# Graph edge convolution with normalization, segment maximum and residual addition

A Trainium2 kernel in raw Bass, and a series of changes to it. Each change is traced through the code, then its result is given.

The first phase normalizes batches of four row tiles of `x_sb`, applies Relu, transposes them and multiplies them by two weight matrices; the sync engine stores the results in `q_table` and `p_table`. The second phase walks the edges in groups of 512 with four slots: the pool engine gathers `q_table` rows, the tensor engine spreads a window of `p_table` over the edges through a one-hot matmul and applies the second layer, and the vector engine runs a segmented maximum scan and adds the selected columns to `outT`. Groups whose first and last destinations lie 128 nodes or more apart send the pool engine into a slower branch that scatters from `ST` to `wide_out`. The last phase transposes `outT` and adds it to `x_sb`. Each engine runs its own software-pipelined program, and named semaphores order every hand-over between engines and DMAs.

## The inputs

The reference program's inputs, by name, type and shape:

~~~text
x: float32 [6250, 128]
src: int32 [100000]
dst: int32 [100000]
L0_gnn_W1: float32 [256, 128]
L0_gnn_b1: float32 [128]
L0_gnn_W2: float32 [128, 128]
L0_gnn_b2: float32 [128]
~~~

## The kernel

This version passes the check below.

~~~python
from contextlib import ExitStack
import concourse.bass as bass
from concourse import mybir
def gnn_kernel(nc, x, src, dst, w1, b1, w2, b2, out):
    f32, bf16, i32 = mybir.dt.float32, mybir.dt.bfloat16, mybir.dt.int32
    ALU, ACT, AX = mybir.AluOpType, mybir.ActivationFunctionType, mybir.AxisListType
    N, F = x.shape
    E = src.shape[0]
    P = 128
    GE = 512
    GT_ = GE // P
    U = 4
    RE = U * GE
    R = -(-E // RE)
    NG = R * U
    E_FULL = (R - 1) * RE
    E_TAIL = E - E_FULL
    NT = -(-N // P)
    N_FULL = (NT - 1) * P
    N_TAIL = N - N_FULL
    BT = 4
    NB = -(-NT // BT)
    assert NT == (NB - 1) * BT + 1 and (NB - 1) % 2 == 0 and 0 < E_TAIL < RE and N_TAIL > 0
    NPAD = (NT + 1) * P
    NO_NODE = N
    WIDE_OFF = 1024.0
    NO_SCATTER = 20000.0
    PENALTY = -3.0e38
    EPS = 1e-5
    LAG = 4
    q_table = nc.dram_tensor("q_table", (N, F), f32, kind="Internal").ap()
    p_table = nc.dram_tensor("p_table", (NPAD, F), f32, kind="Internal").ap()
    rows_dram = nc.dram_tensor("rows_dram", (R, U * 2 * GE), bf16, kind="Internal").ap()
    p_index = nc.dram_tensor("p_index", (R, RE), i32, kind="Internal").ap()
    s_index = nc.dram_tensor("s_index", (R, RE), i32, kind="Internal").ap()
    wide_out = nc.dram_tensor("wide_out", (NT * P, F), f32, kind="Internal").ap()
    ctx = ExitStack()
    with ctx:
        def sb(name, shape, dt):
            return ctx.enter_context(nc.sbuf_tensor(name, shape, dt))
        def sem(name):
            return ctx.enter_context(nc.semaphore(name))
        ident = sb("ident", [P, P], f32)
        ones_row = sb("ones_row", [1, P], bf16)
        iota_part_i = sb("iota_part_i", [P, 1], i32)
        iota_part = sb("iota_part", [P, 1], f32)
        iota_free_i = sb("iota_free_i", [P, P], i32)
        iota_free1 = sb("iota_free1", [P, P], f32)
        eps_col = sb("eps_col", [P, 1], f32)
        w1_sb = sb("w1_sb", [P, 2, F], f32)
        w1_diff = sb("w1_diff", [P, F], f32)
        w2_sb = sb("w2_sb", [P, F], f32)
        b1_col = sb("b1_col", [P, 1], f32)
        b2_col = sb("b2_col", [P, 1], f32)
        zeros = sb("zeros", [P, F], f32)
        x_sb = sb("x_sb", [P, NT, F], f32)
        stats = sb("stats", [P, 2, BT, 6], f32)
        mean_var = sb("mean_var", [P, 2, BT, 2], f32)
        std = sb("std", [P, 2, BT], f32)
        rstd = sb("rstd", [P, 2, BT], f32)
        neg_mean = sb("neg_mean", [P, 2, BT], f32)
        h_sb = sb("h_sb", [P, 2, BT, F], f32)
        hT_sb = sb("hT_sb", [P, 2, BT, P], f32)
        p_rows = sb("p_rows", [P, 2, BT, F], f32)
        q_rows = sb("q_rows", [P, 2, BT, F], f32)
        outT = sb("outT", [P, NPAD], f32)
        outT_block = sb("outT_block", [P, 2, BT * P], f32)
        src_row = sb("src_row", [R, RE], i32)
        src_row_f = sb("src_row_f", [R, RE], f32)
        dst_row = sb("dst_row", [R, U, GE], i32)
        dst_next = sb("dst_next", [R, U, GE], i32)
        dst_before = sb("dst_before", [R, 1], i32)
        rel_i = sb("rel_i", [R, U, GE], i32)
        last = sb("last", [R, RE], f32)
        wide = sb("wide", [R, U], f32)
        wide_off = sb("wide_off", [R, U], f32)
        rel_last = sb("rel_last", [R, RE], f32)
        start = sb("start", [R, RE], f32)
        rowpack = sb("rowpack", [R, U, 2, GE], bf16)
        base_row = sb("base_row", [1, NG], i32)
        end_row = sb("end_row", [1, NG], i32)
        wide_row = sb("wide_row", [1, NG], f32)
        any_wide_i = sb("any_wide_i", [1, 1], i32)
        src_col = sb("src_col", [P, R, U * GT_], i32)
        rel_last_col = sb("rel_last_col", [P, R, U * GT_], f32)
        idx = sb("idx", [P, U, GT_], i32)
        G = sb("G", [P, U, GT_, F], f32)
        p_win = sb("p_win", [P, U, F], f32)
        rowbuf = sb("rowbuf", [1, U, 2, GE], bf16)
        onehot = sb("onehot", [P, 2, GE], f32)
        px_sb = sb("px_sb", [P, 2, GE], f32)
        H = sb("H", [P, 2, GE], f32)
        M = sb("M", [P, 2, GE], f32)
        S = sb("S", [P, 2, GE], f32)
        L = sb("L", [P, 2, GT_, P], f32)
        ST = sb("ST", [P, U, GT_, F], f32)
        idx_p = sb("idx_p", [P, U, GT_], i32)
        idx_s = sb("idx_s", [P, U, GT_], i32)
        bank = [ctx.enter_context(nc.psum_tensor(f"bank{i}", [P, GE], f32)) for i in range(8)]
        hT_ps, p_ps, q_ps = bank[0:2], bank[2:4], bank[4:6]
        col_ps = bank[6:8]
        GT_ps, PX_ps, rel_ps, pen_ps, M_ps, ST_ps, sel_ps = bank[0:7]
        fin_ps = bank[0:2]
        S_ = {n: sem(n) for n in """
            dve_init pool_init ident_ready weights_in wdiff_ready
            src_in dst_in dstn_in before_in before_main edges_memset base_in bias_in
            x_first x_rest x_tail
            stats_done mv_done sqrt_done rstd_done nm_done relu_done transp_done hT_done pq_done q_evac p_evac
            q_stored0 q_stored1 p_stored0 p_stored1 p_zero
            src_f_ready src_T src_col_ready rel_i_ready last_ready wide_ready woff_ready
            rel_row_ready rel_last_ready start_ready pen_ready rel_T rel_col_ready rows_stored anyw_ready dve_small
            idx_staged rel_done onehot_done gt_done px_done px_evac gates sum_done hidden_done m_done m_evac
            pen_done scan_done st_done st_evac L_done sel_done acc_done
            released wide_merged fin_copied fin_T fin_added out_stored outT_zero
            slow_v slow_store slow_idx slow_gather slow_scatter slow_zero
            """.split()}
        gathered = [sem(f"gathered{c}") for c in range(U)]
        win_in = [sem(f"win_in{c}") for c in range(U)]
        row_in = [sem(f"row_in{c}") for c in range(U)]
        def wait(eng, name, value, least):
            if least > 0:
                eng.wait_ge(S_[name] if isinstance(name, str) else name, value)
        def gate(eng):
            eng.sem_inc(S_["gates"], 1)
        T_FIRST, T_BODY, T_END = 6, NB - 1, NB + 3
        X_FIRST = 4
        G_FIRST, G_BODY, G_END = U, NG, NG + 3
        def tiles_of(least):
            return 1 if least == NB - 1 else BT
        block = ctx.enter_context(nc.Block())
        @block.sync
        def _(sp):
            sp.wait_ge(S_["edges_memset"], 5)
            src_full = src[0:E_FULL].rearrange("(r e) -> r e", e=RE)
            src_tail = src[E_FULL:E].rearrange("(r e) -> r e", r=1)
            sp.dma_start(src_row[0:R - 1, :], src_full).then_inc(S_["src_in"], 16)
            sp.dma_start(src_row[R - 1:R, 0:E_TAIL], src_tail).then_inc(S_["src_in"], 16)
            tiles = x[0:N_FULL, :].rearrange("(t p) f -> p t f", p=P)
            half = X_FIRST * BT
            sp.dma_start(x_sb[:, 0:half, :], tiles[:, 0:half, :]).then_inc(S_["x_first"], 16)
            sp.dma_start(w1_sb[:, :, :], w1.rearrange("(a k) f -> k a f", a=2)).then_inc(S_["weights_in"], 16)
            sp.dma_start(x_sb[:, half:NT - 1, :], tiles[:, half:NT - 1, :]).then_inc(S_["x_rest"], 16)
            sp.dma_start(x_sb[0:N_TAIL, NT - 1, :], x[N_FULL:N, :]).then_inc(S_["x_tail"], 16)
            dst_full = dst[0:E_FULL].rearrange("(r e) -> r e", e=RE)
            dst_tail = dst[E_FULL:E].rearrange("(r e) -> r e", r=1)
            dst_flat = dst_row[:, :, :].rearrange("r u e -> r (u e)")
            sp.dma_start(dst_flat[0:R - 1, :], dst_full).then_inc(S_["dst_in"], 16)
            sp.dma_start(dst_flat[R - 1:R, 0:E_TAIL], dst_tail).then_inc(S_["dst_in"], 16)
            next_flat = dst_next[:, :, :].rearrange("r u e -> r (u e)")
            sp.dma_start(next_flat[0:R - 1, :], dst[1:E_FULL + 1].rearrange("(r e) -> r e", e=RE)).then_inc(S_["dstn_in"], 16)
            sp.dma_start(next_flat[R - 1:R, 0:E_TAIL - 1],
                         dst[E_FULL + 1:E].rearrange("(r e) -> r e", r=1)).then_inc(S_["dstn_in"], 16)
            sp.dma_start(w2_sb[:, :], w2).then_inc(S_["bias_in"], 16)
            sp.dma_start(b1_col[:, :], b1.rearrange("(k a) -> k a", a=1)).then_inc(S_["bias_in"], 16)
            sp.dma_start(b2_col[:, :], b2.rearrange("(k a) -> k a", a=1)).then_inc(S_["bias_in"], 16)
            with nc.allow_non_contiguous_dma(reason="one number of each group or row"):
                sp.dma_start(dst_before[1:R, :], bass.AP(dst.tensor, RE - 1, [[RE, R - 1], [1, 1]])).then_inc(S_["before_in"], 16)
                sp.dma_start(base_row[:, :], bass.AP(dst.tensor, 0, [[GE * NG, 1], [GE, NG]])).then_inc(S_["base_in"], 16)
                sp.dma_start(end_row[:, 0:NG - 1], bass.AP(dst.tensor, GE - 1, [[GE * NG, 1], [GE, NG - 1]])).then_inc(S_["base_in"], 16)
            sp.wait_ge(S_["pool_init"], 1)
            sp.dma_start(p_table[N:N_FULL + P, :], zeros[0:P - N_TAIL, :]).then_inc(S_["p_zero"], 16)
            sp.dma_start(p_table[N_FULL + P:NPAD, :], zeros[:, :]).then_inc(S_["p_zero"], 16)
            def store_tables(b, par):
                rows = (b * BT) * P if isinstance(b, int) else b * (BT * P)
                sp.wait_ge(S_["q_evac"], b + 1)
                sp.dma_start(q_table[bass.ds(rows, BT * P), :].rearrange("(t p) f -> p t f", p=P),
                             q_rows[:, par, :, :]).then_inc(S_[f"q_stored{par}"], 16)
                sp.wait_ge(S_["p_evac"], b + 1)
                sp.dma_start(p_table[bass.ds(rows, BT * P), :].rearrange("(t p) f -> p t f", p=P),
                             p_rows[:, par, :, :]).then_inc(S_[f"p_stored{par}"], 16)
            with sp.Fori(0, (NB - 1) // 2) as i:
                for par in range(2):
                    store_tables(i * 2 + par, par)
            sp.wait_ge(S_["q_evac"], NB)
            sp.dma_start(q_table[N_FULL:N, :], q_rows[0:N_TAIL, 0, 0, :]).then_inc(S_["q_stored0"], 16)
            sp.wait_ge(S_["p_evac"], NB)
            sp.dma_start(p_table[N_FULL:N, :], p_rows[0:N_TAIL, 0, 0, :]).then_inc(S_["p_stored0"], 16)
            sp.wait_ge(S_["rel_row_ready"], 1)
            sp.wait_ge(S_["pen_ready"], 1)
            sp.dma_start(rows_dram[:, :], rowpack[:, :, :, :].rearrange("r u a e -> r (u a e)")).then_inc(S_["rows_stored"], 16)
            sp.wait_ge(S_["p_zero"], 32)
            sp.wait_ge(S_["p_stored0"], 16 * ((NB - 1) // 2 + 1))
            sp.wait_ge(S_["p_stored1"], 16 * ((NB - 1) // 2))
            sp.wait_ge(S_["base_in"], 32)
            sp.wait_ge(S_["rows_stored"], 16)
            rows_by_turn = rows_dram.rearrange("r (u c) -> r u c", u=U)
            def load_group(i, c, again):
                j = i * U + c
                if again:
                    sp.wait_ge(S_["px_done"], i * U + (c - U + 1))
                base = sp.value_load(base_row[0:1, bass.ds(j, 1)], min_val=0, max_val=N - 1)
                sp.dma_start(p_win[:, c, :], p_table[bass.ds(base, P), :]).then_inc(win_in[c], 16)
                if again:
                    sp.wait_ge(S_["pen_done"], i * U + (c - U + 1))
                sp.dma_start(rowbuf[0:1, c, :, :].rearrange("o a e -> o (a e)"),
                             rows_by_turn[bass.ds(i, 1), c, :]).then_inc(row_in[c], 16)
            for c in range(U):
                load_group(0, c, False)
            with sp.Fori(1, R) as i:
                for c in range(U):
                    load_group(i, c, True)
            out_tiles = out[0:N_FULL, :].rearrange("(t p) f -> p t f", p=P)
            with sp.Fori(0, NB - 1) as b:
                sp.wait_ge(S_["fin_added"], b + 1)
                sp.dma_start(out[bass.ds(b * (BT * P), BT * P), :].rearrange("(t p) f -> p t f", p=P),
                             x_sb[:, bass.ds(b * BT, BT), :]).then_inc(S_["out_stored"], 16)
            sp.wait_ge(S_["fin_added"], NB)
            sp.dma_start(out[N_FULL:N, :], x_sb[0:N_TAIL, NT - 1, :]).then_inc(S_["out_stored"], 16)
            sp.wait_ge(S_["out_stored"], 16 * NB)
        @block.gpsimd
        def _(pool):
            pool.memset(zeros[:, :], 0.0).then_inc(S_["pool_init"], 1)
            pool.memset(ident[:, :], 0.0).then_inc(S_["pool_init"], 1)
            pool.iota(iota_part_i[:, :], pattern=[[0, 1]], base=0, channel_multiplier=1).then_inc(S_["pool_init"], 1)
            pool.iota(iota_free_i[:, :], pattern=[[1, P]], base=1, channel_multiplier=0).then_inc(S_["pool_init"], 1)
            pool.wait_ge(S_["pool_init"], 2)
            pool.affine_select(out=ident[:, :], in_=ident[:, :], compare_op=ALU.not_equal, fill=1.0, base=0,
                               pattern=[[-1, P]], channel_multiplier=1).then_inc(S_["ident_ready"], 1)
            pool.memset(outT[:, :], 0.0).then_inc(S_["outT_zero"], 1)
            pool.wait_ge(S_["src_in"], 32)
            pool.tensor_copy(src_row_f[:, :], src_row[:, :]).then_inc(S_["src_f_ready"], 1)
            pool.wait_ge(S_["dst_in"], 32)
            pool.tensor_tensor(rel_i[:, :, :], dst_row[:, :, :], dst_row[:, :, 0:1].to_broadcast([R, U, GE]),
                               ALU.subtract).then_inc(S_["rel_i_ready"], 1)
            pool.wait_ge(S_["anyw_ready"], 1)
            any_wide = pool.value_load(any_wide_i[0:1, 0:1], min_val=0, max_val=1)
            pool.wait_ge(S_["q_stored0"], 16 * ((NB - 1) // 2 + 1))
            pool.wait_ge(S_["q_stored1"], 16 * ((NB - 1) // 2))
            def gather(i, c, again, signal):
                pool.wait_ge(S_["idx_staged"], i * U + (c + 1))
                if again:
                    pool.wait_ge(S_["gt_done"], i * U + (c - U + 1))
                gate(pool)
                for t in range(GT_):
                    pool.indirect_dma_start(G[:, c, t, :], None, q_table[:, :],
                                            bass.IndirectOffsetOnAxis(ap=idx[:, c, t:t + 1], axis=0)).then_inc(signal, 16)
            def slow_setup():
                v = [0]
                def chain(instruction):
                    v[0] += 1
                    instruction.then_inc(S_["slow_v"], 1)
                    pool.wait_ge(S_["slow_v"], v[0])
                pool.dma_start(wide_out.rearrange("(t p) f -> p t f", p=P),
                               zeros[:, :].rearrange("p (a f) -> p a f", a=1).to_broadcast([P, NT, F])).then_inc(S_["slow_zero"], 16)
                pool.wait_ge(S_["src_T"], 2)
                d, a = src_row_f, src_row
                by_group = lambda t: t[:, :].rearrange("r (u e) -> r u e", u=U)
                spread = wide[:, :].rearrange("r (u o) -> r u o", o=1).to_broadcast([R, U, GE])
                chain(pool.tensor_copy(d[:, :], dst_row[:, :, :].rearrange("r u e -> r (u e)")))
                chain(pool.tensor_scalar(d[:, :], d[:, :], -float(NO_NODE), None, ALU.add))
                chain(pool.tensor_tensor(by_group(d), by_group(d), spread, ALU.mult))
                chain(pool.tensor_scalar(a[:, :], d[:, :], float(NO_NODE), None, ALU.add))
                pool.dma_start(p_index[:, :], a[:, :]).then_inc(S_["slow_store"], 16)
                pool.wait_ge(S_["slow_store"], 16)
                chain(pool.tensor_copy(d[:, :], dst_row[:, :, :].rearrange("r u e -> r (u e)")))
                chain(pool.tensor_scalar(d[:, :], d[:, :], -NO_SCATTER, None, ALU.add))
                chain(pool.tensor_tensor(by_group(d), by_group(d), spread, ALU.mult))
                pool.wait_ge(S_["last_ready"], 1)
                chain(pool.tensor_tensor(d[:, :], d[:, :], last[:, :], ALU.mult))
                chain(pool.tensor_scalar(a[:, :], d[:, :], NO_SCATTER, None, ALU.add))
                pool.dma_start(s_index[:, :], a[:, :]).then_inc(S_["slow_store"], 16)
                pool.wait_ge(S_["slow_store"], 32)
                pool.wait_ge(S_["slow_zero"], 16)
                pool.wait_ge(S_["p_zero"], 32)
                pool.wait_ge(S_["p_stored0"], 16 * ((NB - 1) // 2 + 1))
                pool.wait_ge(S_["p_stored1"], 16 * ((NB - 1) // 2))
            p_cols = p_index.rearrange("r (u t p) -> p (r u) t", p=P, t=GT_)
            s_cols = s_index.rearrange("r (u t p) -> p (r u) t", p=P, t=GT_)
            def slow_gather(i, c, again):
                j = i * U + c
                if again:
                    pool.wait_ge(S_["slow_scatter"], (j - (U - 1)) * (16 * GT_))
                with nc.allow_non_contiguous_dma(reason="an index per partition"):
                    gate(pool)
                    pool.dma_start(idx_p[:, c, :].rearrange("p (o t) -> p o t", o=1),
                                   p_cols[:, bass.ds(j, 1), :]).then_inc(S_["slow_idx"], 16)
                    pool.wait_ge(S_["slow_idx"], (j * 2 + 1) * 16)
                    gate(pool)
                    pool.dma_start(idx_s[:, c, :].rearrange("p (o t) -> p o t", o=1),
                                   s_cols[:, bass.ds(j, 1), :]).then_inc(S_["slow_idx"], 16)
                    pool.wait_ge(S_["slow_idx"], (j * 2 + 2) * 16)
                gather(i, c, again, S_["slow_gather"])
                pool.wait_ge(S_["slow_gather"], (j + 1) * (16 * GT_))
                gate(pool)
                for t in range(GT_):
                    pool.indirect_dma_start(G[:, c, t, :], None, p_table[:, :],
                                            bass.IndirectOffsetOnAxis(ap=idx_p[:, c, t:t + 1], axis=0),
                                            compute_op=ALU.add).then_inc(gathered[c], 16)
            def slow_scatter(i, c):
                j = i * U + c
                pool.wait_ge(S_["st_evac"], j + 1)
                gate(pool)
                for t in range(GT_):
                    pool.indirect_dma_start(wide_out[:, :], bass.IndirectOffsetOnAxis(ap=idx_s[:, c, t:t + 1], axis=0),
                                            ST[:, c, t, :], None, bounds_check=N - 1, oob_is_err=False
                                            ).then_inc(S_["slow_scatter"], 16)
                pool.wait_ge(S_["slow_scatter"], (j + 1) * (16 * GT_))
                pool.sem_inc(S_["released"], 1)
            pool.sem_inc(S_["released"], U)
            with pool.If(any_wide > 0):
                slow_setup()
                for c in range(U):
                    slow_gather(0, c, False)
                with pool.Fori(1, R) as i:
                    for c in range(U):
                        slow_scatter(i - 1, c)
                        slow_gather(i, c, True)
                for c in range(U):
                    slow_scatter(R - 1, c)
                pool.dma_start(x_sb[:, :, :], wide_out.rearrange("(t p) f -> p t f", p=P),
                               accum_op=ALU.add).then_inc(S_["slow_zero"], 16)
                pool.wait_ge(S_["slow_zero"], 32)
                pool.sem_inc(S_["wide_merged"], 1)
            with pool.Else():
                pool.sem_inc(S_["released"], NG)
                for c in range(U):
                    gather(0, c, False, gathered[c])
                with pool.Fori(1, R) as i:
                    for c in range(U):
                        gather(i, c, True, gathered[c])
                pool.sem_inc(S_["wide_merged"], 1)
        @block.scalar
        def _(act):
            act.wait_ge(S_["dve_init"], 2)
            def table_step(s, lo, hi, turn):
                if hi <= NB - 1:
                    n, par = tiles_of(lo), lo % 2
                    act.wait_ge(S_["mv_done"], s + 1)
                    wait(act, "nm_done", s - 1, lo - 1)
                    act.activation(std[:, par, 0:n], mean_var[:, par, 0:n, 1], ACT.Sqrt,
                                   bias=eps_col[:, :]).then_inc(S_["sqrt_done"], 1)
                if lo >= 1 and hi - 1 <= NB - 1:
                    n, par = tiles_of(lo - 1), (lo - 1) % 2
                    act.wait_ge(S_["nm_done"], s)
                    wait(act, "transp_done", s - 2, lo - 2)
                    for t in range(n):
                        tile = (s - 1) * BT + t
                        i = act.activation(h_sb[:, par, t, :], x_sb[:, bass.ds(tile, 1), :].rearrange("p o f -> p (o f)"), ACT.Relu,
                                           bias=neg_mean[:, par, t:t + 1], scale=rstd[:, par, t:t + 1])
                    i.then_inc(S_["relu_done"], 1)
                if lo >= 2 and hi - 2 <= NB - 1:
                    n, par = tiles_of(lo - 2), (lo - 2) % 2
                    act.wait_ge(S_["transp_done"], s - 1)
                    wait(act, "pq_done", s - 3, lo - 3)
                    act.activation(hT_sb[:, par, 0:n, :].rearrange("p t n -> p (t n)"), hT_ps[par][:, 0:n * P],
                                   ACT.Copy).then_inc(S_["hT_done"], 1)
                if lo >= 3 and hi - 3 <= NB - 1:
                    n, par = tiles_of(lo - 3), (lo - 3) % 2
                    act.wait_ge(S_["pq_done"], s - 2)
                    if hi - 3 >= 2:
                        act.wait_ge(S_[f"q_stored{par}"], (turn + (lo - 3) // 2) * 16)
                    act.activation(q_rows[:, par, 0:n, :].rearrange("p t n -> p (t n)"), q_ps[par][:, 0:n * P],
                                   ACT.Copy).then_inc(S_["q_evac"], 1)
            for s in range(T_FIRST):
                table_step(s, s, s, 0)
            with act.Fori(0, (T_BODY - T_FIRST) // 2) as i:
                for c in range(2):
                    table_step(i * 2 + (T_FIRST + c), T_FIRST + c, T_BODY - 2 + c, i)
            for s in range(T_BODY, T_END):
                table_step(s, s, s, 0)
            for half in range(2):
                act.wait_ge(S_["src_T"], half + 1)
                m = 8 * half
                act.activation(src_col[:, :, m:m + 8],
                               col_ps[half][:, 0:8 * R].rearrange("p (m r) -> p r m", m=8), ACT.Copy).then_inc(S_["src_col_ready"], 1)
            act.wait_ge(S_["src_col_ready"], 2)
            act.wait_ge(S_["bias_in"], 48)
            def stage_index(j, c, k):
                r = j // U if isinstance(j, int) else k
                act.activation(idx[:, c, :].rearrange("p (o t) -> p o t", o=1),
                               src_col[:, bass.ds(r, 1), c * GT_:(c + 1) * GT_], ACT.Copy).then_inc(S_["idx_staged"], 1)
            for c in range(U):
                stage_index(c, c, None)
            def group_step(s, lo, hi, turn):
                if hi + U <= NG - 1:
                    c = lo % U
                    act.wait_ge(gathered[c], (turn + 1) * (16 * GT_))
                    stage_index(s + U, c, turn + 1)
                if lo >= 1 and hi - 1 <= NG - 1:
                    act.wait_ge(S_["sum_done"], s)
                    wait(act, "m_done", s - 2, lo - 2)
                    act.activation(H[:, (lo - 1) % 2, :], px_sb[:, (lo - 1) % 2, :], ACT.Relu).then_inc(S_["hidden_done"], 1)
                if hi <= NG - 1:
                    wait(act, "hidden_done", s - 1, lo - 1)
                    act.wait_ge(S_["px_done"], s + 1)
                    act.activation(px_sb[:, lo % 2, :], PX_ps[:, :], ACT.Identity, bias=b1_col[:, :]).then_inc(S_["px_evac"], 1)
                if lo >= 1 and hi - 1 <= NG - 1:
                    act.wait_ge(S_["m_done"], s)
                    wait(act, "scan_done", s - 2, lo - 2)
                    act.activation(M[:, (lo - 1) % 2, :], M_ps[:, :], ACT.Identity, bias=b2_col[:, :]).then_inc(S_["m_evac"], 1)
                if lo >= 2 and hi - 2 <= NG - 1:
                    act.wait_ge(S_["st_done"], s - 1)
                    act.wait_ge(S_["released"], s - 1)
                    act.activation(ST[:, (lo - 2) % U, :, :].rearrange("p t f -> p (t f)"), ST_ps[:, :],
                                   ACT.Copy).then_inc(S_["st_evac"], 1)
            for s in range(U):
                group_step(s, s, s, 0)
            with act.Fori(1, R - 1) as i:
                for c in range(U):
                    group_step(i * U + c, U + c, (R - 2) * U + c, i)
            for s in range(NG - U, G_END):
                group_step(s, s, s, R - 1)
            def fin_copy(b, par, n, again):
                if again:
                    act.wait_ge(S_["fin_T"], b - 1)
                act.activation(outT_block[:, par, 0:n * P], outT[:, bass.ds(b * (BT * P), n * P)],
                               ACT.Copy).then_inc(S_["fin_copied"], 1)
            act.wait_ge(S_["acc_done"], NG)
            fin_copy(0, 0, BT, False)
            fin_copy(1, 1, BT, False)
            with act.Fori(1, (NB - 1) // 2) as i:
                for par in range(2):
                    fin_copy(i * 2 + par, par, BT, True)
            fin_copy(NB - 1, 0, 1, True)
        @block.tensor
        def _(pe):
            pe.wait_ge(S_["ident_ready"], 1)
            pe.wait_ge(S_["wdiff_ready"], 1)
            def columns(rows, half, name):
                for m in range(8):
                    k = 8 * half + m
                    i = pe.transpose(col_ps[half][:, m * R:(m + 1) * R], rows[:, k * P:(k + 1) * P], ident[0:R, 0:R])
                i.then_inc(S_[name], 1)
            pe.wait_ge(S_["src_f_ready"], 1)
            for half in range(2):
                columns(src_row_f, half, "src_T")
            def table_step(s, lo, hi, turn):
                if lo >= 1 and hi - 1 <= NB - 1:
                    n, par = tiles_of(lo - 1), (lo - 1) % 2
                    pe.wait_ge(S_["relu_done"], s)
                    wait(pe, "hT_done", s - 2, lo - 2)
                    for t in range(n):
                        i = pe.transpose(hT_ps[par][:, t * P:(t + 1) * P], h_sb[:, par, t, :], ident[:, :])
                    i.then_inc(S_["transp_done"], 1)
                if lo >= 2 and hi - 2 <= NB - 1:
                    n, par = tiles_of(lo - 2), (lo - 2) % 2
                    pe.wait_ge(S_["hT_done"], s - 1)
                    wait(pe, "q_evac", s - 3, lo - 3)
                    wait(pe, "p_evac", s - 3, lo - 3)
                    for t in range(n):
                        pe.matmul(p_ps[par][:, t * P:(t + 1) * P], hT_sb[:, par, t, :], w1_diff[:, :], start=True, stop=True)
                        i = pe.matmul(q_ps[par][:, t * P:(t + 1) * P], hT_sb[:, par, t, :], w1_sb[:, 1, :], start=True, stop=True)
                    i.then_inc(S_["pq_done"], 1)
            for s in range(T_FIRST):
                table_step(s, s, s, 0)
            with pe.Fori(0, (T_BODY - T_FIRST) // 2) as i:
                for c in range(2):
                    table_step(i * 2 + (T_FIRST + c), T_FIRST + c, T_BODY - 2 + c, i)
            for s in range(T_BODY, T_END):
                table_step(s, s, s, 0)
            pe.wait_ge(S_["rel_last_ready"], 1)
            pe.wait_ge(S_["src_col_ready"], 2)
            for half in range(2):
                columns(rel_last, half, "rel_T")
            def broadcast_rel(c, s, lo):
                pe.matmul(rel_ps[:, :], ones_row[0:1, :], rowbuf[0:1, c, 0, :], start=True, stop=True).then_inc(S_["rel_done"], 1)
            pe.wait_ge(S_["q_evac"], NB)
            pe.wait_ge(S_["p_evac"], NB)
            pe.wait_ge(S_["rel_col_ready"], 2)
            pe.wait_ge(S_["bias_in"], 48)
            pe.wait_ge(row_in[0], 16)
            broadcast_rel(0, 0, 0)
            def group_step(s, lo, hi, turn):
                c = lo % U
                if hi <= NG - 1:
                    pe.wait_ge(gathered[c], (turn + 1) * (16 * GT_))
                    wait(pe, "sum_done", s, lo)
                    for t in range(GT_):
                        i = pe.transpose(GT_ps[:, t * P:(t + 1) * P], G[:, c, t, :], ident[:, :])
                    i.then_inc(S_["gt_done"], 1)
                    pe.wait_ge(win_in[c], (turn + 1) * 16)
                    pe.wait_ge(S_["onehot_done"], s + 1)
                    wait(pe, "px_evac", s, lo)
                    pe.matmul(PX_ps[:, :], p_win[:, c, :], onehot[:, lo % 2, :], start=True, stop=True).then_inc(S_["px_done"], 1)
                if hi + 1 <= NG - 1:
                    nxt = (lo + 1) % U
                    pe.wait_ge(row_in[nxt], (turn + 1 + (1 if nxt == 0 else 0)) * 16)
                    broadcast_rel(nxt, s + 1, lo + 1)
                if lo >= 1 and hi - 1 <= NG - 1:
                    pe.wait_ge(S_["hidden_done"], s)
                    wait(pe, "m_evac", s - 1, lo - 1)
                    pe.matmul(M_ps[:, :], w2_sb[:, :], H[:, (lo - 1) % 2, :], start=True, stop=True).then_inc(S_["m_done"], 1)
                    wait(pe, "scan_done", s - 1, lo - 1)
                    pe.matmul(pen_ps[:, :], ones_row[0:1, :], rowbuf[0:1, (lo - 1) % U, 1, :],
                              start=True, stop=True).then_inc(S_["pen_done"], 1)
                if lo >= 2 and hi - 2 <= NG - 1:
                    pe.wait_ge(S_["scan_done"], s - 1)
                    wait(pe, "st_evac", s - 2, lo - 2)
                    for t in range(GT_):
                        i = pe.transpose(ST_ps[:, t * P:(t + 1) * P], S[:, (lo - 2) % 2, t * P:(t + 1) * P], ident[:, :])
                    i.then_inc(S_["st_done"], 1)
                if lo >= 3 and hi - 3 <= NG - 1:
                    pe.wait_ge(S_["st_evac"], s - 2)
                    pe.wait_ge(S_["L_done"], s - 2)
                    wait(pe, "acc_done", s - 3, lo - 3)
                    for t in range(GT_):
                        i = pe.matmul(sel_ps[:, 0:P], ST[:, (lo - 3) % U, t, :], L[:, (lo - 3) % 2, t, :],
                                      start=(t == 0), stop=(t == GT_ - 1))
                    i.then_inc(S_["sel_done"], 1)
            for s in range(U):
                group_step(s, s, s, 0)
            with pe.Fori(1, R - 1) as i:
                for c in range(U):
                    group_step(i * U + c, U + c, (R - 2) * U + c, i)
            for s in range(NG - U, G_END):
                group_step(s, s, s, R - 1)
            def fin_transpose(b, par, n, again):
                pe.wait_ge(S_["fin_copied"], b + 1)
                if again:
                    pe.wait_ge(S_["fin_added"], b - 1)
                for t in range(n):
                    i = pe.transpose(fin_ps[par][:, t * P:(t + 1) * P], outT_block[:, par, t * P:(t + 1) * P], ident[:, :])
                i.then_inc(S_["fin_T"], 1)
            fin_transpose(0, 0, BT, False)
            fin_transpose(1, 1, BT, False)
            with pe.Fori(1, (NB - 1) // 2) as i:
                for par in range(2):
                    fin_transpose(i * 2 + par, par, BT, True)
            fin_transpose(NB - 1, 0, 1, True)
        @block.vector
        def _(dve):
            dve.memset(src_row[:, :], 0).then_inc(S_["edges_memset"], 1)
            dve.memset(dst_row[:, :, :], NO_NODE).then_inc(S_["edges_memset"], 1)
            dve.memset(dst_next[:, :, :], NO_NODE).then_inc(S_["edges_memset"], 1)
            dve.memset(dst_before[:, :], -1).then_inc(S_["edges_memset"], 1)
            dve.memset(x_sb[:, NT - 1, :], 0.0).then_inc(S_["edges_memset"], 1)
            dve.memset(eps_col[:, :], EPS).then_inc(S_["dve_init"], 1)
            dve.memset(ones_row[:, :], 1.0).then_inc(S_["dve_init"], 1)
            dve.memset(end_row[:, NG - 1:NG], NO_NODE).then_inc(S_["dve_init"], 1)
            dve.wait_ge(S_["pool_init"], 4)
            dve.tensor_copy(iota_part[:, :], iota_part_i[:, :]).then_inc(S_["dve_init"], 1)
            dve.tensor_copy(iota_free1[:, :], iota_free_i[:, :]).then_inc(S_["dve_init"], 1)
            dve.wait_ge(S_["weights_in"], 16)
            dve.tensor_tensor(w1_diff[:, :], w1_sb[:, 0, :], w1_sb[:, 1, :], ALU.subtract).then_inc(S_["wdiff_ready"], 1)
            dve.wait_ge(S_["x_first"], 16)
            def table_step(s, lo, hi, turn):
                if hi <= NB - 1:
                    n, par = tiles_of(lo), lo % 2
                    if lo == hi == X_FIRST:
                        dve.wait_ge(S_["x_rest"], 16)
                    if n == 1:
                        dve.wait_ge(S_["x_tail"], 16)
                    wait(dve, "mv_done", s - 1, lo - 1)
                    for t in range(n):
                        i = dve.bn_stats(stats[:, par, t, :], x_sb[:, bass.ds(s * BT + t, 1), :].rearrange("p o f -> p (o f)"))
                    i.then_inc(S_["stats_done"], 1)
                    wait(dve, "nm_done", s - 1, lo - 1)
                    dve.wait_ge(S_["stats_done"], s + 1)
                    gate(dve)
                    for t in range(n):
                        i = dve.bn_aggr(mean_var[:, par, t, :], stats[:, par, t, :])
                    i.then_inc(S_["mv_done"], 1)
                if lo >= 1 and hi - 1 <= NB - 1:
                    n, par = tiles_of(lo - 1), (lo - 1) % 2
                    dve.wait_ge(S_["sqrt_done"], s)
                    dve.reciprocal(rstd[:, par, 0:n], std[:, par, 0:n]).then_inc(S_["rstd_done"], 1)
                    dve.wait_ge(S_["rstd_done"], s)
                    dve.scalar_tensor_tensor(neg_mean[:, par, 0:n], mean_var[:, par, 0:n, 0], -1.0, rstd[:, par, 0:n],
                                             ALU.mult, ALU.mult).then_inc(S_["nm_done"], 1)
                if lo >= 3 and hi - 3 <= NB - 1:
                    n, par = tiles_of(lo - 3), (lo - 3) % 2
                    dve.wait_ge(S_["pq_done"], s - 2)
                    if hi - 3 >= 2:
                        dve.wait_ge(S_[f"p_stored{par}"], (turn + (lo - 3) // 2) * 16)
                    dve.tensor_copy(p_rows[:, par, 0:n, :].rearrange("p t n -> p (t n)"), p_ps[par][:, 0:n * P]
                                    ).then_inc(S_["p_evac"], 1)
            for s in range(T_FIRST):
                table_step(s, s, s, 0)
            with dve.Fori(0, (T_BODY - T_FIRST) // 2) as i:
                for c in range(2):
                    table_step(i * 2 + (T_FIRST + c), T_FIRST + c, T_BODY - 2 + c, i)
            for s in range(T_BODY, T_END):
                table_step(s, s, s, 0)
            dve.wait_ge(S_["base_in"], 32)
            dve.wait_ge(S_["dve_init"], 5)
            dve.tensor_tensor(wide_row[:, :], end_row[:, :], base_row[:, :], ALU.subtract).then_inc(S_["dve_small"], 1)
            dve.wait_ge(S_["dve_small"], 1)
            dve.tensor_scalar(end_row[:, :], wide_row[:, :], float(P) - 0.5, None, ALU.is_ge).then_inc(S_["dve_small"], 1)
            dve.wait_ge(S_["dve_small"], 2)
            dve.reduce_max(any_wide_i[:, :], end_row[:, :], AX.X).then_inc(S_["anyw_ready"], 1)
            dve.wait_ge(S_["rel_i_ready"], 1)
            dve.tensor_scalar(wide[:, :], rel_i[:, :, GE - 1], float(P) - 0.5, None, ALU.is_ge).then_inc(S_["wide_ready"], 1)
            dve.wait_ge(S_["wide_ready"], 1)
            dve.tensor_scalar(wide_off[:, :], wide[:, :], WIDE_OFF, None, ALU.mult).then_inc(S_["woff_ready"], 1)
            dve.wait_ge(S_["woff_ready"], 1)
            dve.tensor_tensor(rowpack[:, :, 0, :], rel_i[:, :, :],
                              wide_off[:, :].rearrange("r (u o) -> r u o", o=1).to_broadcast([R, U, GE]),
                              ALU.add).then_inc(S_["rel_row_ready"], 1)
            dve.wait_ge(S_["dst_in"], 32)
            dve.wait_ge(S_["dstn_in"], 32)
            dve.tensor_tensor(last[:, :].rearrange("r (u e) -> r u e", u=U), dst_row[:, :, :], dst_next[:, :, :],
                              ALU.not_equal).then_inc(S_["last_ready"], 1)
            dve.wait_ge(S_["before_in"], 16)
            dve.tensor_tensor(start[:, 0:1], dst_row[:, 0, 0:1], dst_before[:, :], ALU.not_equal).then_inc(S_["start_ready"], 1)
            dve.wait_ge(S_["last_ready"], 1)
            dve.tensor_scalar(rowpack[:, 0, 1, 1:GE], last[:, 0:GE - 1], PENALTY, None, ALU.mult)
            dve.tensor_scalar(rowpack[:, 1:U, 1, :], last[:, GE - 1:RE - 1].rearrange("r (u e) -> r u e", u=U - 1),
                              PENALTY, None, ALU.mult)
            dve.wait_ge(S_["start_ready"], 1)
            dve.tensor_scalar(rowpack[:, 0, 1, 0:1], start[:, 0:1], PENALTY, None, ALU.mult).then_inc(S_["pen_ready"], 1)
            dve.wait_ge(S_["rel_row_ready"], 1)
            dve.scalar_tensor_tensor(rel_last[:, :].rearrange("r (u e) -> r u e", u=U), rowpack[:, :, 0, :], 1.0,
                                     last[:, :].rearrange("r (u e) -> r u e", u=U), ALU.add, ALU.mult
                                     ).then_inc(S_["rel_last_ready"], 1)
            for half in range(2):
                dve.wait_ge(S_["rel_T"], half + 1)
                dve.tensor_copy(rel_last_col[:, :, 8 * half:8 * half + 8],
                                col_ps[half][:, 0:8 * R].rearrange("p (m r) -> p r m", m=8)).then_inc(S_["rel_col_ready"], 1)
            dve.wait_ge(S_["rel_col_ready"], 2)
            dve.wait_ge(S_["outT_zero"], 1)
            def one_hot(s, lo):
                dve.wait_ge(S_["rel_done"], s + 1)
                wait(dve, "px_done", s - 1, lo - 1)
                dve.tensor_scalar(onehot[:, lo % 2, :], rel_ps[:, :], iota_part[:, 0:1], None,
                                  ALU.is_equal).then_inc(S_["onehot_done"], 1)
            one_hot(0, 0)
            def group_step(s, lo, hi, turn):
                if hi <= NG - 1:
                    dve.wait_ge(S_["gt_done"], s + 1)
                    dve.wait_ge(S_["px_evac"], s + 1)
                    dve.tensor_tensor(px_sb[:, lo % 2, :], GT_ps[:, :], px_sb[:, lo % 2, :], ALU.add
                                      ).then_inc(S_["sum_done"], 1)
                if hi + 1 <= NG - 1:
                    one_hot(s + 1, lo + 1)
                if lo >= 1 and hi - 1 <= NG - 1:
                    dve.wait_ge(S_["m_evac"], s)
                    dve.wait_ge(S_["pen_done"], s)
                    wait(dve, "st_done", s - 2, lo - 2)
                    wait(dve, "scan_done", s - 1, lo - 1)
                    k = (lo - 1) % 2
                    initial = 0.0 if lo == 1 else S[:, 1 - k, GE - 1:GE]
                    dve.tensor_tensor_scan(S[:, k, :], pen_ps[:, :], M[:, k, :], initial, ALU.add, ALU.max
                                           ).then_inc(S_["scan_done"], 1)
                if lo >= 2 and hi - 2 <= NG - 1:
                    wait(dve, "sel_done", s - 3, lo - 3)
                    row = (lo - 2) // U if lo == hi else (turn - 1 if lo % U < 2 else turn)
                    for t in range(GT_):
                        m = ((lo - 2) % U) * GT_ + t
                        i = dve.tensor_scalar(L[:, (lo - 2) % 2, t, :], iota_free1[:, :],
                                              rel_last_col[:, bass.ds(row, 1), m:m + 1].rearrange("p o t -> p (o t)"),
                                              None, ALU.is_equal)
                    i.then_inc(S_["L_done"], 1)
                if lo >= 3 and hi - 3 <= NG - 1:
                    base = dve.value_load(base_row[0:1, bass.ds(s - 3, 1)], min_val=0, max_val=N - 1)
                    dve.wait_ge(S_["sel_done"], s - 2)
                    wait(dve, "acc_done", s - 3, lo - 3)
                    dve.tensor_tensor(outT[:, bass.ds(base, P)], outT[:, bass.ds(base, P)], sel_ps[:, 0:P],
                                      ALU.add).then_inc(S_["acc_done"], 1)
            for s in range(U):
                group_step(s, s, s, 0)
            with dve.Fori(1, R - 1) as i:
                for c in range(U):
                    group_step(i * U + c, U + c, (R - 2) * U + c, i)
            for s in range(NG - U, G_END):
                group_step(s, s, s, R - 1)
            dve.wait_ge(S_["wide_merged"], 1)
            def fin_add(b, par, n):
                dve.wait_ge(S_["fin_T"], b + 1)
                tiles = x_sb[:, bass.ds(b * BT, n), :].rearrange("p t f -> p (t f)")
                dve.tensor_tensor(tiles, tiles, fin_ps[par][:, 0:n * P], ALU.add).then_inc(S_["fin_added"], 1)
            with dve.Fori(0, (NB - 1) // 2) as i:
                for par in range(2):
                    fin_add(i * 2 + par, par, BT)
            fin_add(NB - 1, 0, 1)
_INS = ['x', 'src', 'dst', 'L0_gnn_W1', 'L0_gnn_b1', 'L0_gnn_W2', 'L0_gnn_b2']
def kernel(**inputs):
    import numpy as _np
    import concourse.bacc as _bacc
    from concourse import mybir as _mybir
    from concourse.bass_utils import run_bass_kernel_spmd as _run
    nc = _bacc.Bacc("TRN2", target_bir_lowering=False, num_devices=1)
    arrays, args = {}, []
    for name in _INS:
        a = _np.ascontiguousarray(inputs[name])
        arrays[f"in_{name}_dram"] = a
        args.append(nc.dram_tensor(f"in_{name}_dram", a.shape, _mybir.dt.from_np(a.dtype), kind="ExternalInput").ap())
    shape = inputs["x"].shape
    args.append(nc.dram_tensor("out_0_dram", shape, _mybir.dt.float32, kind="ExternalOutput").ap())
    gnn_kernel(nc, *args)
    r = _run(nc, [arrays], core_ids=[0])
    return r.results[0]["out_0_dram"]
~~~

## The check

Each version is built for the chip and then run in the instruction-level simulator with its race detector on. The run must end, and the outputs must be finite and agree with the reference within bounds. A version can fail by a data race (a PSUM bank conflict among them), a semaphore race, a deadlock, NaN or inf, wrong values, a read of memory that it has not written, or a refusal by the build. The simulator fills memory that was never written with NaN and refuses most reads of bytes that still belong to an earlier tile.

## Change 1, to the kernel above

~~~diff
--- before.py
+++ after.py
@@ -268,14 +268,10 @@
             s_cols = s_index.rearrange("r (u t p) -> p (r u) t", p=P, t=GT_)
             def slow_gather(i, c, again):
                 j = i * U + c
-                if again:
-                    pool.wait_ge(S_["slow_scatter"], (j - (U - 1)) * (16 * GT_))
                 with nc.allow_non_contiguous_dma(reason="an index per partition"):
-                    gate(pool)
                     pool.dma_start(idx_p[:, c, :].rearrange("p (o t) -> p o t", o=1),
                                    p_cols[:, bass.ds(j, 1), :]).then_inc(S_["slow_idx"], 16)
                     pool.wait_ge(S_["slow_idx"], (j * 2 + 1) * 16)
-                    gate(pool)
                     pool.dma_start(idx_s[:, c, :].rearrange("p (o t) -> p o t", o=1),
                                    s_cols[:, bass.ds(j, 1), :]).then_inc(S_["slow_idx"], 16)
                     pool.wait_ge(S_["slow_idx"], (j * 2 + 2) * 16)
~~~

In `slow_gather`, the change drops the `slow_scatter` wait made when `again` is set, and both `gate(pool)` calls ahead of the `idx_p` and `idx_s` loads. Two things are to be checked: whether every earlier read of `idx_p[:, c]` and `idx_s[:, c]` has finished before they are reloaded, and whether each index load is still held by the `wait_ge` calls in front of it.

In the pool loop `slow_scatter(i - 1, c)` stands directly ahead of `slow_gather(i, c, True)`. It ends by waiting for `slow_scatter` at (j + 1) * 64 with j = (i - 1) * 4 + c. The dropped wait asked for (i * 4 + c - 3) * 64, which is the same number, so the scatters that read `idx_s[:, c]` have landed. The accumulating gathers that read `idx_p[:, c]` add 64 to `gathered[c]`. The tensor engine awaits that before transposing `G`, and the `st_evac` that the scatter awaits lies further down the same chain. In round 0 neither buffer has a reader.

`gates` is incremented but no wait names it. The `idx_p` load stands behind the scatter's wait, or in round 0 behind `slow_setup`, which awaits `slow_store` at 32. The `idx_s` load keeps `slow_idx` at (j * 2 + 1) * 16 in front of it. The Trainium skill, "DMA: Bandwidth & Descriptors", says that such waits happen on the issuing sequencer before dispatch, so both loads remain held.

Verdict: it passes the check.

Result: the version passed the check.

## Change 2, to the kernel above

~~~diff
--- before.py
+++ after.py
@@ -390,7 +390,8 @@
                     act.activation(M[:, (lo - 1) % 2, :], M_ps[:, :], ACT.Identity, bias=b2_col[:, :]).then_inc(S_["m_evac"], 1)
                 if lo >= 2 and hi - 2 <= NG - 1:
                     act.wait_ge(S_["st_done"], s - 1)
-                    act.wait_ge(S_["released"], s - 1)
+                    wait(act, "sel_done", s - 5, lo - 5)
+                    wait(act, "released", s - 5, lo - 5)
                     act.activation(ST[:, (lo - 2) % U, :, :].rearrange("p t f -> p (t f)"), ST_ps[:, :],
                                    ACT.Copy).then_inc(S_["st_evac"], 1)
             for s in range(U):
~~~

Before the scalar engine writes `ST`, the wait for `released` at `s - 1` gives way to conditional waits for `sel_done` and `released` at `s - 5`. Two things are to be checked: whether the previous `slow_scatter` from an `ST` slot has finished before that slot is rewritten, and whether its previous selection matmuls have finished at every step, including those where `lo - 5` is not positive.

Step `s` writes group s - 2 into a slot last used by group s - 6. `released` starts with `U` = 4, so a count of s - 5 alone covers only s - 9 scatters. In the wide branch, however, `slow_gather` for group s - 2 is issued after `slow_scatter` has awaited 64 * (s - 5), the landing of group s - 6. The write needs `st_done` at s - 1, which descends through `scan_done`, `m_evac`, `sum_done` and `gt_done` from that gather's `gathered[c]`. The old scatter has therefore finished. The other branch scatters nothing.

In the loop `lo` is 4 to 7, so positions 4 and 5 get no new wait on any turn. The matmuls that read group s - 6 are issued in tensor step s - 3, and the transposes behind `st_done` in step s. The Trainium skill, "TensorE: Matmul & The Clock Gate", says that matmuls start and complete in program order, so `st_done` covers them.

Where `sel_done` is awaited, the count s - 5 comes from tensor step s - 3, which needs nothing of the scalar engine later than its step s - 3, and `released` is asked for less than before, so no circle forms.

Verdict: it passes the check.

Result: the version passed the check.

## Change 3, on top of change 2

~~~diff
--- before.py
+++ after.py
@@ -136,7 +136,7 @@
             sp.dma_start(src_row[0:R - 1, :], src_full).then_inc(S_["src_in"], 16)
             sp.dma_start(src_row[R - 1:R, 0:E_TAIL], src_tail).then_inc(S_["src_in"], 16)
             tiles = x[0:N_FULL, :].rearrange("(t p) f -> p t f", p=P)
-            half = X_FIRST * BT
+            half = T_FIRST * BT
             sp.dma_start(x_sb[:, 0:half, :], tiles[:, 0:half, :]).then_inc(S_["x_first"], 16)
             sp.dma_start(w1_sb[:, :, :], w1.rearrange("(a k) f -> k a f", a=2)).then_inc(S_["weights_in"], 16)
             sp.dma_start(x_sb[:, half:NT - 1, :], tiles[:, half:NT - 1, :]).then_inc(S_["x_rest"], 16)
@@ -296,7 +296,6 @@
                                             ).then_inc(S_["slow_scatter"], 16)
                 pool.wait_ge(S_["slow_scatter"], (j + 1) * (16 * GT_))
                 pool.sem_inc(S_["released"], 1)
-            pool.sem_inc(S_["released"], U)
             with pool.If(any_wide > 0):
                 slow_setup()
                 for c in range(U):
@@ -537,8 +536,6 @@
             def table_step(s, lo, hi, turn):
                 if hi <= NB - 1:
                     n, par = tiles_of(lo), lo % 2
-                    if lo == hi == X_FIRST:
-                        dve.wait_ge(S_["x_rest"], 16)
                     if n == 1:
                         dve.wait_ge(S_["x_tail"], 16)
                     wait(dve, "mv_done", s - 1, lo - 1)
@@ -567,6 +564,7 @@
                                     ).then_inc(S_["p_evac"], 1)
             for s in range(T_FIRST):
                 table_step(s, s, s, 0)
+            dve.wait_ge(S_["x_rest"], 16)
             with dve.Fori(0, (T_BODY - T_FIRST) // 2) as i:
                 for c in range(2):
                     table_step(i * 2 + (T_FIRST + c), T_FIRST + c, T_BODY - 2 + c, i)
~~~

The change enlarges the first `x_sb` load to `T_FIRST * BT` tiles, moves the `x_rest` wait to after the first table steps, and drops the initial `released` increment of `U`. Two things are to be checked: whether every `x_sb` tile is covered by `x_first`, `x_rest` or `x_tail` before it is read, and whether `released` reaches each awaited count without depending on the step that waits.

`half` is now 6 * 4 = 24. Steps 0 to 5 run `bn_stats` on tiles 0 to 23, which `x_first` covers. Step 6 opens the loop at tile 24, and `dve.wait_ge(S_["x_rest"], 16)` stands in front of that loop. The last batch has `n == 1` and awaits `x_tail`. The scalar engine's `Relu` awaits `nm_done`, which is computed after the same batch's `bn_stats`, so it inherits each of these waits.

The scalar step awaits `released` at s - 5 where `lo` is 6 or more. In the `Else` branch the pool engine adds `NG` before its first gather, and s - 5 is at most NG - 4. In the wide branch the count s - 5 means that groups 0 to s - 6 are scattered. The scatter of group s - 6 awaits `st_evac` at s - 5, which scalar step s - 4 makes.

The pool queue reaches that scatter after the gathers up to group s - 3. These need indices staged in step s - 7 and `gt_done` of group s - 7. Everything required precedes step s. Positions 4 and 5 await no count, and their slot is guarded by the gather issued behind the old scatter.

Verdict: it passes the check.

Result: the version passed the check.

## Change 4, to the kernel above

~~~diff
--- before.py
+++ after.py
@@ -536,8 +536,6 @@
             def table_step(s, lo, hi, turn):
                 if hi <= NB - 1:
                     n, par = tiles_of(lo), lo % 2
-                    if lo == hi == X_FIRST:
-                        dve.wait_ge(S_["x_rest"], 16)
                     if n == 1:
                         dve.wait_ge(S_["x_tail"], 16)
                     wait(dve, "mv_done", s - 1, lo - 1)
~~~

The change removes from the vector engine's `table_step` the wait for `x_rest` made at step `X_FIRST`. Two things are to be checked: whether every `bn_stats` read of `x_sb` tiles from `half` onward is ordered after the load that fills them, and whether the scalar engine's `Relu` reads of those tiles are ordered after it too.

`half` is `X_FIRST * BT` = 16, so `x_first` fills tiles 0 to 15 and `x_rest` fills tile 16 up to NT - 2. In step s the vector engine's `bn_stats` reads tiles 4s to 4s + 3, so step 4 begins with tile 16. Before it the engine has awaited `weights_in` and `x_first`, which count other DMAs, and semaphores of the compute chain such as `mv_done`. `x_tail` is awaited only when `n == 1`.

The removed line held the kernel's only wait on `x_rest`. All these loads leave the sync engine's queue, but the Trainium skill, "DMA: Bandwidth & Descriptors", says that completion is not FIFO per issuing engine. The step 4 read of `x_sb` thus has nothing that orders it after the `x_rest` write, which is a data race.

The scalar engine's `Relu` reads batch 4 in step 5 after `nm_done` reaches 5. That count descends from the unordered `bn_stats` and carries no `x_rest` either. The same fault is there, but it is met later because it follows those statistics.

Verdict: it fails with a data race.

Result: the version failed with a data race.

~~~text
RaceCondition: Single-core race (core 0)
READ(x_sb) without proper synchronization with prior op WRITE(x_sb) that updates x_rest to 16, but this READ only waited on x_rest >= 0.
Prior Instruction I-57 :  SP DMACopy out=[dt.float32@x_sb_set+2048:[[6272, 128], [128, 32], [1, 128]]] in=[dt.float32@in_x_dram_set+262144:[[512, 32], [16384, 32], [1, 512]]] queue=qSPDynamicHW mode=Copy oob_is_err=True cce_op=AluOpType.bypass single_packet=False dst_dge_shape=(262144, 4, 512, 32, 1048576, 32, 0, 1) ant_dge_precooked=False  update:S[x_rest]+=16
Current Instruction I-2223 : DVE BNStats wait:S[mv_done]>=3 out=[dt.float32@stats_set:[[48, 128], [1, 6]]] in=[dt.float32@x_sb_set+2048:[[6272, 128], [1, 128]]] 
~~~

## Change 5, on top of change 3

~~~diff
--- before.py
+++ after.py
@@ -122,8 +122,16 @@
                 eng.wait_ge(S_[name] if isinstance(name, str) else name, value)
         def gate(eng):
             eng.sem_inc(S_["gates"], 1)
-        T_FIRST, T_BODY, T_END = 6, NB - 1, NB + 3
-        X_FIRST = 4
+        def run(eng, step, first, body, end, unroll):
+            turns = (body - first) // unroll
+            for s in range(first):
+                step(s, s, s)
+            with eng.Fori(0, turns) as i:
+                for c in range(unroll):
+                    step(i * unroll + (first + c), first + c, first + c + (turns - 1) * unroll)
+            for s in range(first + turns * unroll, end):
+                step(s, s, s)
+        T_FIRST, T_BODY, T_END = 4, NB - 1, NB + 3
         G_FIRST, G_BODY, G_END = U, NG, NG + 3
         def tiles_of(least):
             return 1 if least == NB - 1 else BT
@@ -321,7 +329,7 @@
         @block.scalar
         def _(act):
             act.wait_ge(S_["dve_init"], 2)
-            def table_step(s, lo, hi, turn):
+            def table_step(s, lo, hi):
                 if hi <= NB - 1:
                     n, par = tiles_of(lo), lo % 2
                     act.wait_ge(S_["mv_done"], s + 1)
@@ -346,17 +354,20 @@
                 if lo >= 3 and hi - 3 <= NB - 1:
                     n, par = tiles_of(lo - 3), (lo - 3) % 2
                     act.wait_ge(S_["pq_done"], s - 2)
-                    if hi - 3 >= 2:
-                        act.wait_ge(S_[f"q_stored{par}"], (turn + (lo - 3) // 2) * 16)
+                    if lo - 3 >= 2:
+                        count = ((lo - 3) // 2) * 16 if lo == hi else (loop_turn[0] + (T_FIRST + (lo - T_FIRST) - 3) // 2) * 16
+                        act.wait_ge(S_[f"q_stored{par}"], count)
                     act.activation(q_rows[:, par, 0:n, :].rearrange("p t n -> p (t n)"), q_ps[par][:, 0:n * P],
                                    ACT.Copy).then_inc(S_["q_evac"], 1)
+            loop_turn = [0]
             for s in range(T_FIRST):
-                table_step(s, s, s, 0)
+                table_step(s, s, s)
             with act.Fori(0, (T_BODY - T_FIRST) // 2) as i:
+                loop_turn[0] = i
                 for c in range(2):
-                    table_step(i * 2 + (T_FIRST + c), T_FIRST + c, T_BODY - 2 + c, i)
+                    table_step(i * 2 + (T_FIRST + c), T_FIRST + c, T_BODY - 2 + c)
             for s in range(T_BODY, T_END):
-                table_step(s, s, s, 0)
+                table_step(s, s, s)
             for half in range(2):
                 act.wait_ge(S_["src_T"], half + 1)
                 m = 8 * half
@@ -424,7 +435,7 @@
             pe.wait_ge(S_["src_f_ready"], 1)
             for half in range(2):
                 columns(src_row_f, half, "src_T")
-            def table_step(s, lo, hi, turn):
+            def table_step(s, lo, hi):
                 if lo >= 1 and hi - 1 <= NB - 1:
                     n, par = tiles_of(lo - 1), (lo - 1) % 2
                     pe.wait_ge(S_["relu_done"], s)
@@ -441,13 +452,7 @@
                         pe.matmul(p_ps[par][:, t * P:(t + 1) * P], hT_sb[:, par, t, :], w1_diff[:, :], start=True, stop=True)
                         i = pe.matmul(q_ps[par][:, t * P:(t + 1) * P], hT_sb[:, par, t, :], w1_sb[:, 1, :], start=True, stop=True)
                     i.then_inc(S_["pq_done"], 1)
-            for s in range(T_FIRST):
-                table_step(s, s, s, 0)
-            with pe.Fori(0, (T_BODY - T_FIRST) // 2) as i:
-                for c in range(2):
-                    table_step(i * 2 + (T_FIRST + c), T_FIRST + c, T_BODY - 2 + c, i)
-            for s in range(T_BODY, T_END):
-                table_step(s, s, s, 0)
+            run(pe, table_step, T_FIRST, T_BODY, T_END, 2)
             pe.wait_ge(S_["rel_last_ready"], 1)
             pe.wait_ge(S_["src_col_ready"], 2)
             for half in range(2):
@@ -533,7 +538,7 @@
             dve.wait_ge(S_["weights_in"], 16)
             dve.tensor_tensor(w1_diff[:, :], w1_sb[:, 0, :], w1_sb[:, 1, :], ALU.subtract).then_inc(S_["wdiff_ready"], 1)
             dve.wait_ge(S_["x_first"], 16)
-            def table_step(s, lo, hi, turn):
+            def table_step(s, lo, hi):
                 if hi <= NB - 1:
                     n, par = tiles_of(lo), lo % 2
                     if n == 1:
@@ -558,18 +563,21 @@
                 if lo >= 3 and hi - 3 <= NB - 1:
                     n, par = tiles_of(lo - 3), (lo - 3) % 2
                     dve.wait_ge(S_["pq_done"], s - 2)
-                    if hi - 3 >= 2:
-                        dve.wait_ge(S_[f"p_stored{par}"], (turn + (lo - 3) // 2) * 16)
+                    if lo - 3 >= 2:
+                        count = ((lo - 3) // 2) * 16 if lo == hi else (loop_turn[0] + (lo - 3) // 2) * 16
+                        dve.wait_ge(S_[f"p_stored{par}"], count)
                     dve.tensor_copy(p_rows[:, par, 0:n, :].rearrange("p t n -> p (t n)"), p_ps[par][:, 0:n * P]
                                     ).then_inc(S_["p_evac"], 1)
+            loop_turn = [0]
             for s in range(T_FIRST):
-                table_step(s, s, s, 0)
+                table_step(s, s, s)
             dve.wait_ge(S_["x_rest"], 16)
             with dve.Fori(0, (T_BODY - T_FIRST) // 2) as i:
+                loop_turn[0] = i
                 for c in range(2):
-                    table_step(i * 2 + (T_FIRST + c), T_FIRST + c, T_BODY - 2 + c, i)
+                    table_step(i * 2 + (T_FIRST + c), T_FIRST + c, T_BODY - 2 + c)
             for s in range(T_BODY, T_END):
-                table_step(s, s, s, 0)
+                table_step(s, s, s)
             dve.wait_ge(S_["base_in"], 32)
             dve.wait_ge(S_["dve_init"], 5)
             dve.tensor_tensor(wide_row[:, :], end_row[:, :], base_row[:, :], ALU.subtract).then_inc(S_["dve_small"], 1)
~~~

The change sets `T_FIRST` to 4, adds a `run` helper for the tensor engine's table loop, and replaces `turn` with `loop_turn` and a store wait conditioned on `lo - 3 >= 2`. Two things are to be checked: whether `run` issues every table step once with the same bounds, and whether each overwrite of `q_rows` and `p_rows` waits for the last store from that `par`.

`run` receives first = 4 and unroll = 2. It issues steps 0 to 3, then 4 to T_BODY - 1 in the loop, then the tail from `T_BODY`. Its upper bound, first + c + (turns - 1) * 2, equals T_BODY - 2 + c because NB - 1 is even. Each step is issued once with the same bounds.

In the loop `lo` is 4 or 5. At position 5 the count is (i + 1) * 16 on parity 0, which matches the stores made. At position 4, `lo - 3` is 1, so `if lo - 3 >= 2` is false and no turn gets a store wait. These are batches 1 + 2i, with `par` 1. Turn 0 writes batch 1 to `p_rows[:, 1]`, which the sync engine's DMA reads and reports on `p_stored1`. Turn 1 writes batch 3 there with no wait for `p_stored1`; it awaits `pq_done` at 4, which says nothing about that DMA. The overwrite races with the store.

`q_rows` has the same hole. The scalar engine's step 6 `Relu` calls await `nm_done` at 6, which the vector engine signals just before its `p_rows` copy. Four Relus and the `hT_sb` copy still precede the `q_rows` write, so `p_rows` is met first.

Verdict: it fails with a data race.

Result: the version failed with a data race.

~~~text
RaceCondition: Single-core race (core 0)
WRITE(p_rows) without proper synchronization with prior op READ(p_rows) that updates p_stored1 to 16, but this WRITE only waited on p_stored1 >= 0. The prior op is SDMA packets on HWDGE queue of SP (qSPDynamicHW) engines 0,1,2,3,4,5,6,7,8,9,10,11,12,13,14,15 (#20 on engine 0).
Prior Instruction I-102 :  SP DMACopy wait:S[p_evac]>=R[SP_tmp_91] out=[dt.float32@p_table_set:R[SP_tmp_98][[128, 128], [16384, 4], [1, 128]], R64[SP_bcreg1_lo:SP_bcreg1_hi]] in=[dt.float32@p_rows_set+512:[[1024, 128], [128, 4], [1, 128]], R64[SP_bcreg1_lo:SP_bcreg1_hi]] queue=qSPDynamicHW mode=Copy oob_is_err=True cce_op=AluOpType.bypass single_packet=False ant_dge_precooked=True  update:S[p_stored1]+=16
[cut]
~~~
